# LSTM with residual, then a condition-generated low-rank GELU adapter

A Trainium2 kernel in raw Bass, and a series of changes to it. Each change is traced through the code, then its result is given.

The kernel runs a 256-step LSTM over 16 sequences in 32 blocks of 8 steps, and applies the adapter to finished blocks while later steps run. For each step the scalar engine copies the input projection from `seed` into the PSUM banks `z_bank[0]`, `z_bank[1]` and `o_bank`, the tensor engine adds the recurrent matmuls with `start=False`, the scalar engine takes the tanh of the gates, and the vector engine forms cell and hidden state and transposes the latter into `h_t`. The sync queue loads inputs, weights and seeds and stores the output, while GpSimd loads `b2_row`, builds most of the constants and adds `x_t` to `h_t` in `xp` or `xp_early`. During the first blocks the engines also make the low-rank adapter weights from `cond`. Each engine has its own instruction stream, and explicit semaphores, whose thresholds in the step loop mostly follow the step count `n` or the block index, order all sharing between them.

## The inputs

The reference program's inputs, by name, type and shape:

~~~text
x: float32 [16, 256, 256]
cond_1024: float32 [16, 256]
L0_cond_Wx: float32 [256, 1024]
L0_cond_Wh: float32 [256, 1024]
L0_cond_b: float32 [1024]
L1_cond_base_up: float32 [256, 256]
L1_cond_base_down: float32 [256, 256]
L1_cond_ln_gamma: float32 [256]
L1_cond_ln_beta: float32 [256]
L1_cond_W1: float32 [256, 256]
L1_cond_bias1: float32 [256]
L1_cond_W2: float32 [256, 8192]
L1_cond_bias2: float32 [8192]
~~~

## The kernel

This version passes the check below.

~~~python
from contextlib import ExitStack
import concourse.bass as bass
from concourse import mybir
F32 = mybir.dt.float32
ALU = mybir.AluOpType
ACT = mybir.ActivationFunctionType
AX = mybir.AxisListType
B, T, D, H = 16, 256, 256, 256
G = 4
P = 128
NQ, NM, C = 4, 2, 32
TB = 8
NBLK = T // TB
RANK = 8
GC = 3 * C
OC = NM * C
ZW = NM * GC + OC
OG = NM
XQ = NQ
XW = G * H // XQ
LN_EPS = 1e-5
QUARTERS = (1, 2, 0, 3)
W_STEPS = 6
EARLY = 3
N_PIECES = 8
PIECES = ((0, 0, 0, 2, 2, 4, 5, 7, 8), (0, 1, 2, 3, 4, 5, 6, 7, 8), (0, 1, 3, 4, 5, 6, 6, 6, 8))
EVACUATE_AT = (1, 3, 5, 7)
N_X = 4
WARM_UP = 4
def lstm_adapter(nc, x, cond, Wx, Wh, b, base_up, base_down, gamma, beta, W1, bias1, W2, bias2, out):
    ctx = ExitStack()
    with ctx:
        def sb(name, shape):
            return ctx.enter_context(nc.sbuf_tensor(name, shape, F32))
        def psum(name):
            return ctx.enter_context(nc.psum_tensor(name, [P, 512], F32))
        def sem(name):
            return ctx.enter_context(nc.semaphore(name))
        ident = sb("ident", [P, P])
        zeros = sb("zeros", [P, P])
        ones = sb("ones", [P, P])
        gelu_0 = sb("gelu_0", [1, 1])
        one_win = sb("one_win", [1, 3 * B])
        own_row = sb("own_row", [P, B])
        neg_half = sb("neg_half", [B, 1])
        b_row = sb("b_row", [1, G * H])
        wx = sb("wx", [P, NM, G * H])
        wh = sb("wh", [P, NM, G * H])
        b_all = sb("b_all", [P, G * H])
        down_raw = sb("down_raw", [P, NM, D])
        down = sb("down", [P, NM, D])
        up_raw = sb("up_raw", [P, NM, D])
        up_t = sb("up_t", [P, 2, D])
        a1_t = sb("a1_t", [P, D])
        b2_t = sb("b2_t", [P, D])
        b1_w = sb("b1_w", [P, 2, P])
        a2_w = sb("a2_w", [P, NM, P])
        c_in = sb("c_in", [B, D])
        c_gamma = sb("c_gamma", [B, D])
        c_beta = sb("c_beta", [B, D])
        c_mid = sb("c_mid", [B, D])
        c_sq = sb("c_sq", [B, D])
        c_norm = sb("c_norm", [B, D])
        c_stat = sb("c_stat", [B, 5])
        c_t = sb("c_t", [P, 2, B])
        w1 = sb("w1", [P, 2, D])
        b1_col = sb("b1_col", [P, 2])
        hid_win = sb("hid_win", [P, 2, 3 * B])
        w2_tiles = [sb(f"w2_{n}", [P, 2, D * RANK]) for n in range(3)]
        w2 = {q: w2_tiles[n % 3] for n, q in enumerate(QUARTERS)}
        b2_row = sb("b2_row", [1, 4, D * RANK])
        w_tmp = sb("w_tmp", [P, 2, D])
        x_nat = [sb(f"x_nat{i}", [P, D]) for i in range(2)]
        x_t = [sb(f"x_t{i}", [P, NM, P]) for i in range(N_X)]
        proj = [sb(f"proj{i}", [P, G * H]) for i in range(2)]
        seed = [sb(f"seed{i}", [P, TB, ZW]) for i in range(2)]
        h_first = sb("h_first", [P, NM, B])
        gates = [[sb(f"gates{i}_{m}", [P, GC + C]) for m in range(NM)] for i in range(2)]
        gate_o = sb("gate_o", [P, OC])
        prod = [sb(f"prod{m}", [P, 2 * C]) for m in range(NM)]
        tanc = [sb(f"tanc{m}", [P, C]) for m in range(NM)]
        hid = [sb(f"hid{m}", [P, C]) for m in range(NM)]
        h_t = [sb(f"h_t{i}", [P, NM, TB, 32]) for i in range(2)]
        xp = [sb(f"xp{i}", [P, NM, P]) for i in range(2)]
        xp_early = [sb(f"xp_early{i}", [P, NM, P]) for i in range(EARLY)]
        lanes = range(2)
        u_own = [sb(f"u_own{i}", [P, P]) for i in lanes]
        v_own = [sb(f"v_own{i}", [P, P]) for i in lanes]
        act_t = [sb(f"act_t{i}", [P, 2, P]) for i in lanes]
        y_t = [sb(f"y_t{i}", [P, NM, P]) for i in lanes]
        y_nat = [[sb(f"y_nat{lane}_{i}", [P, D]) for i in range(2)] for lane in lanes]
        z_bank = [psum(f"z{m}") for m in range(NM)]
        o_bank = psum("z_o")
        aux = psum("aux")
        out_bank = psum("out_bank")
        x_bank = [psum(f"x_bank{i}") for i in range(2)]
        mid_bank, up_bank = (aux, x_bank[0]), (out_bank, x_bank[1])
        consts_made = sem("consts_made")
        zeroed = sem("zeroed")
        w_loaded = {n: sem(f"{n}_loaded") for n in
                    ("wx_if", "wx_og", "wh", "b", "down", "up", "ln", "cond", "w1", "b2row")}
        w2_loaded = [sem(f"w2_loaded{q}") for q in range(4)]
        wx_ready, wh_ready = sem("wx_ready"), sem("wh_ready")
        b_psum = sem("b_psum")
        b_ready, down_ready = sem("b_ready"), sem("down_ready")
        bits_set = sem("bits_set")
        seeds_zeroed = sem("seeds_zeroed")
        h0_psum = sem("h0_psum")
        ln_step, ln_pow = sem("ln_step"), sem("ln_pow")
        cond_t_psum, cond_t_ready = sem("cond_t_psum"), sem("cond_t_ready")
        hidden_psum, hidden_ready = sem("hidden_psum"), sem("hidden_ready")
        up_psum, up_ready = sem("up_psum"), sem("up_ready")
        w_psum, w_copied = sem("w_psum"), sem("w_copied")
        wt_psum, wt_ready = sem("wt_psum"), sem("wt_ready")
        x_loaded = [sem(f"x_loaded{i}") for i in range(2)]
        xt_psum, xt_ready = sem("xt_psum"), sem("xt_ready")
        xz_psum, xz_ready = sem("xz_psum"), sem("xz_ready")
        seed_loaded = [sem(f"seed_loaded{i}") for i in range(2)]
        both = range(NM)
        seeded = [sem(f"seeded{m}") for m in both]
        seeded_o, zo_ready, gate_o_ready = sem("seeded_o"), sem("zo_ready"), sem("gate_o_ready")
        z_ready = [sem(f"z_ready{m}") for m in both]
        gates_ready = [sem(f"gates_ready{m}") for m in both]
        prod_ready = [sem(f"prod_ready{m}") for m in both]
        cell_ready = [sem(f"cell_ready{m}") for m in both]
        tanc_ready = [sem(f"tanc_ready{m}") for m in both]
        hid_ready = [sem(f"hid_ready{m}") for m in both]
        ht_ready = [sem(f"ht_ready{m}") for m in both]
        xp_ready = sem("xp_ready")
        u_psum, u_ready = ([sem(f"{n}{i}") for i in lanes] for n in ("u_psum", "u_ready"))
        mid_psum, act_ready = ([sem(f"{n}{i}") for i in lanes] for n in ("mid_psum", "act_ready"))
        v_psum, v_ready = ([sem(f"{n}{i}") for i in lanes] for n in ("v_psum", "v_ready"))
        out_psum, y_ready = ([sem(f"{n}{i}") for i in lanes] for n in ("out_psum", "y_ready"))
        yt_psum, y_copied = ([sem(f"{n}{i}") for i in lanes] for n in ("yt_psum", "y_copied"))
        stored = [[sem(f"stored{lane}_{i}") for i in range(2)] for lane in lanes]
        block = ctx.enter_context(nc.Block())
        def gate_cols(t, gate):
            quadrants = t[:, :].rearrange("p (j n) -> p j n", n=ZW)
            if gate == 2:
                return quadrants[:, :, NM * GC:ZW].rearrange("p j (m c) -> p m j c", c=C)
            place = {0: 0, 1: 1, 3: 2}[gate]
            return quadrants[:, :, 0:NM * GC].rearrange("p j (m g c) -> p g m j c", m=NM, c=C)[:, place]
        class Blk:
            def __init__(self, it, par, shift=0):
                self.k = it * 2 + par + shift
                self.par, self.turn, self.p = self.k % 2, self.k // 2, par
            def plus(self, n):
                return Blk(0, 0, self.k + n)
            def at_least(self, n):
                return self.k >= n
            def exists(self):
                return 0 <= self.k < NBLK
        def schedule(one_block):
            for pair in range(NBLK // 2):
                for par in range(2):
                    one_block(Blk(pair, par), pair < NBLK // 2 - 1)
        class Job:
            def __init__(self, blk, lane):
                self.blk, self.lane = blk, lane
                self.seq = blk.plus(-EARLY) if lane == 0 else blk
                self.xp = xp[blk.par] if lane == 0 else xp_early[blk.k]
        def follower(k):
            return Job(k.plus(-1), 0) if k.at_least(EARLY + 1) else None
        def early(k):
            n = k.k - (NBLK - 2)
            return Job(Blk(0, 0, n), 1) if 0 <= n < EARLY else None
        end = Blk(NBLK // 2, 0)
        last, last_early = follower(end), early(end)
        @block.sync
        def _(sp):
            def load_x(f):
                first = f.k * TB
                if f.at_least(2):
                    sp.wait_ge(xt_psum, f.k - 1)
                sp.dma_start(x_nat[f.par][:, :], x[:, first:first + TB, :]).then_inc(x_loaded[f.par], 16)
            def load_seed(f):
                consumed = f.k * TB - TB
                if f.at_least(2):
                    for gone in (*seeded, seeded_o):
                        sp.wait_ge(gone, consumed)
                else:
                    sp.wait_ge(seeds_zeroed, f.k + 1)
                sp.wait_ge(xz_ready, f.k * XQ + XQ)
                for j in range(NQ):
                    sp.dma_start(seed[f.par][32 * j:32 * j + B, :, :], proj[f.par][:, ZW * j:ZW * (j + 1)])\
                      .then_inc(seed_loaded[f.par], 16)
            def store_y(a):
                first = a.blk.k * TB
                sp.wait_ge(y_copied[a.lane], a.seq.k + 1)
                sp.dma_start(out[:, first:first + TB, :], y_nat[a.lane][a.seq.par][:, :])\
                  .then_inc(stored[a.lane][a.seq.par], 16)
            by_half = "(m p) n -> p m n"
            def load_cols(dst, src, lo, src_lo, n, name):
                sp.dma_start(dst[:, :, lo:lo + n], src.rearrange(by_half, m=NM)[:, :, src_lo:src_lo + n])\
                  .then_inc(w_loaded[name], 16)
            w2_q = W2.rearrange("(k p) (q n) -> q p k n", p=P, q=4)
            def load_w2(q):
                sp.dma_start(w2[q][:, :, :], w2_q[q]).then_inc(w2_loaded[q], 16)
            load_x(Blk(0, 0))
            sp.dma_start(b_row[:, :], b.rearrange("(a n) -> a n", a=1)).then_inc(w_loaded["b"], 16)
            load_cols(wx, Wx, 0, 0, 2 * H, "wx_if")
            load_cols(wx, Wx, 2 * H, 2 * H, 2 * H, "wx_og")
            sp.dma_start(c_in[:, :], cond).then_inc(w_loaded["cond"], 16)
            load_cols(wh, Wh, 2 * H, 3 * H, H, "wh")
            load_cols(wh, Wh, 0, 0, 2 * H, "wh")
            load_cols(wh, Wh, 3 * H, 2 * H, H, "wh")
            load_x(Blk(0, 1))
            sp.dma_start(c_gamma[:, :], gamma.partition_broadcast(B)).then_inc(w_loaded["ln"], 16)
            sp.dma_start(c_beta[:, :], beta.partition_broadcast(B)).then_inc(w_loaded["ln"], 16)
            load_seed(Blk(0, 0))
            load_x(Blk(0, 0, 2))
            sp.dma_start(w1[:, :, :], W1.rearrange("(k p) n -> p k n", p=P)).then_inc(w_loaded["w1"], 16)
            sp.dma_start(b1_col[:, :], bias1.rearrange("(k p) -> p k", p=P),
                         allow_slow_non_contiguous=True).then_inc(w_loaded["w1"], 16)
            load_cols(up_raw, base_up, 0, 0, D, "up")
            load_w2(QUARTERS[0])
            load_seed(Blk(0, 1))
            load_cols(down_raw, base_down, 0, 0, D, "down")
            def one_block(k, front):
                if k.plus(3).exists():
                    load_x(k.plus(3))
                if not k.at_least(1):
                    load_w2(QUARTERS[1])
                if front:
                    load_seed(k.plus(2))
                if not k.at_least(1):
                    load_w2(QUARTERS[2])
                if not k.at_least(2) and k.k == 1:
                    sp.wait_ge(w_psum, 1)
                    load_w2(QUARTERS[3])
                done = follower(k.plus(-1))
                if done and done.seq.exists():
                    store_y(done)
                if early(k):
                    store_y(early(k))
            schedule(one_block)
            store_y(follower(Blk(NBLK // 2 - 1, 1)))
            store_y(last_early)
            store_y(last)
            for lane, jobs in enumerate((NBLK - EARLY, EARLY)):
                for i in range(2):
                    sp.wait_ge(stored[lane][i], 16 * ((jobs + 1 - i) // 2))
        @block.scalar
        def _(act):
            act.wait_ge(zeroed, 1)
            act.activation(gelu_0[:, :], zeros[0:1, 0:1], ACT.Gelu)
            def evacuate_x(f):
                act.wait_ge(xt_psum, f.k + 1)
                if f.at_least(N_X):
                    act.wait_ge(xp_ready, (f.k - N_X + 1) * 2)
                act.activation(x_t[f.k % N_X][:, :, :],
                               aux[:, 0:NM * P].rearrange("p (m t) -> p m t", m=NM), ACT.Copy,
                               scale=2.0).then_inc(xt_ready, 1)
            def seed_bank(buf, s, m):
                act.activation(z_bank[m][:, 0:GC], seed[buf][:, s, GC * m:GC * (m + 1)], ACT.Copy)\
                   .then_inc(seeded[m], 1)
            def seed_o(buf, s):
                act.activation(o_bank[:, 0:OC], seed[buf][:, s, NM * GC:ZW], ACT.Copy).then_inc(seeded_o, 1)
            def gelu_mid(a):
                act.wait_ge(mid_psum[a.lane], a.seq.k + 1)
                if a.seq.at_least(1):
                    act.wait_ge(out_psum[a.lane], a.seq.k)
                act.activation(act_t[a.lane][:, :, :],
                               mid_bank[a.lane][:, 0:2 * P].rearrange("p (l t) -> p l t", l=2),
                               ACT.Gelu).then_inc(act_ready[a.lane], 1)
            def copy_y(a):
                act.wait_ge(yt_psum[a.lane], a.seq.k + 1)
                if a.seq.at_least(2):
                    act.wait_ge(stored[a.lane][a.seq.par], a.seq.turn * 16)
                act.activation(y_nat[a.lane][a.seq.par][:, :], up_bank[a.lane][:, 0:D], ACT.Copy).then_inc(y_copied[a.lane], 1)
            def make_weights(k, s):
                if k == 0 and s == 3:
                    act.wait_ge(w_loaded["w1"], 32)
                    act.wait_ge(hidden_psum, 1)
                    for i in range(2):
                        act.activation(hid_win[:, i, B:2 * B], aux[:, i * B:(i + 1) * B], ACT.Gelu,
                                       bias=b1_col[:, i:i + 1]).then_inc(hidden_ready, 1)
                if k == 0 and s in (4, 5):
                    act.wait_ge(up_psum, s - 3)
                    act.activation(up_t[:, s - 4, :], out_bank[:, 0:D], ACT.Copy).then_inc(up_ready, 1)
                if k >= 1 and ((k - 1) * TB + s) % W_STEPS == W_STEPS - 1:
                    n = ((k - 1) * TB + s) // W_STEPS
                    q = QUARTERS[n]
                    act.wait_ge(w_psum, n + 1)
                    src = out_bank[:, 0:D]
                    if q == 0:
                        ins = act.activation(a1_t[:, :], src, ACT.Copy)
                    elif q == 1:
                        ins = act.activation(w_tmp[:, 0, :], src, ACT.Copy)
                    elif q == 2:
                        ins = act.activation(w_tmp[:, 1, :], src, ACT.Copy, scale=0.5)
                    else:
                        ins = act.activation(b2_t[:, :], src, ACT.Copy)
                    ins.then_inc(w_copied, 1)
                if k == 2 and s in (2, 6):
                    n = s // 4
                    act.wait_ge(wt_psum, n + 1)
                    act.activation((b1_w, a2_w)[n][:, :, :], aux[:, 0:2 * P].rearrange("p (l t) -> p l t", l=2),
                                   ACT.Copy).then_inc(wt_ready, 1)
            def double_g(t, lo, ready):
                act.activation(t[:, :, lo:lo + H], t[:, :, lo:lo + H], ACT.Copy, scale=2.0).then_inc(ready, 1)
            evacuate_x(Blk(0, 0))
            act.wait_ge(w_loaded["wx_og"], 16)
            double_g(wx, 3 * H, wx_ready)
            evacuate_x(Blk(0, 1))
            act.wait_ge(w_loaded["wh"], 48)
            double_g(wh, 2 * H, wh_ready)
            act.wait_ge(bits_set, 1)
            act.wait_ge(seed_loaded[0], 16 * NQ)
            for m in both:
                seed_bank(0, 0, m)
            seed_o(0, 0)
            def one_block(k, front):
                a, e, done = follower(k), early(k), follower(k.plus(-1))
                for s in range(TB):
                    n = k.k * TB + (s + 1)
                    more = s < TB - 1 or front or k.p == 0
                    ahead, s_next = (k, s + 1) if s < TB - 1 else (k.plus(1), 0)
                    def gates_of(m):
                        act.wait_ge(z_ready[m], n)
                        act.activation(gates[s % 2][m][:, 0:GC], z_bank[m][:, 0:GC], ACT.Tanh,
                                       scale=0.25).then_inc(gates_ready[m], 1)
                    def tanh_o(m):
                        cols = slice(C * m, C * (m + 1))
                        return act.activation(gate_o[:, cols], o_bank[:, cols], ACT.Tanh, scale=0.25)
                    def tanh_cell(m):
                        act.wait_ge(cell_ready[m], n)
                        act.activation(tanc[m][:, :], gates[(s + 1) % 2][m][:, GC:GC + C], ACT.Tanh,
                                       scale=0.5).then_inc(tanc_ready[m], 1)
                    gates_of(0)
                    gates_of(1)
                    act.wait_ge(zo_ready, n)
                    tanh_o(0)
                    tanh_cell(0)
                    tanh_o(1).then_inc(gate_o_ready, 1)
                    if more:
                        act.wait_ge(gates_ready[0], n)
                        seed_bank(ahead.par, s_next, 0)
                    tanh_cell(1)
                    if more:
                        act.wait_ge(gates_ready[1], n)
                        seed_bank(ahead.par, s_next, 1)
                        act.wait_ge(gate_o_ready, n)
                        seed_o(ahead.par, s_next)
                    if s == TB - 2 and (front or k.p == 0):
                        ahead = k.plus(1)
                        act.wait_ge(seed_loaded[ahead.par], (ahead.turn + 1) * (16 * NQ))
                    if s == 0 and not k.at_least(1):
                        evacuate_x(k.plus(2))
                    if not k.at_least(EARLY + 1):
                        make_weights(k.k, s)
                    if s == 2 and e:
                        gelu_mid(e)
                    if s == 3 and a:
                        gelu_mid(a)
                    if s == 0 and done and done.seq.exists():
                        copy_y(done)
                    if s == 7 and e:
                        copy_y(e)
                    if s == (6 if a else 7) and k.plus(3).exists():
                        evacuate_x(k.plus(3))
            schedule(one_block)
            copy_y(follower(Blk(NBLK // 2 - 1, 1)))
            gelu_mid(last_early)
            gelu_mid(last)
            copy_y(last_early)
            copy_y(last)
        @block.tensor
        def _(pe):
            def transpose_x(f, halves):
                if 0 in halves:
                    pe.wait_ge(x_loaded[f.par], (f.turn + 1) * 16)
                for m in halves:
                    ins = pe.transpose(aux[:, m * P:(m + 1) * P], x_nat[f.par][:, m * P:(m + 1) * P], ident[:, :])
                if 1 in halves:
                    ins.then_inc(xt_psum, 1)
            def project(f, pieces):
                for i in pieces:
                    q, kc = i // 2, i % 2
                    if i == 0:
                        pe.wait_ge(xt_ready, f.k + 1)
                    if kc == 0 and not f.at_least(1):
                        if q == 0:
                            pe.wait_ge(w_loaded["wx_if"], 16)
                        if q == 1:
                            pe.wait_ge(b_ready, 3)
                        if q == 2:
                            pe.wait_ge(w_loaded["wx_og"], 16)
                        if q == 3:
                            pe.wait_ge(wx_ready, 1)
                    if kc == 0 and (f.at_least(1) or q >= 2):
                        pe.wait_ge(xz_ready, f.k * XQ + (q - 1))
                    ins = pe.matmul(x_bank[q % 2][:, 0:XW], x_t[f.k % N_X][:, kc, :], wx[:, kc, q * XW:(q + 1) * XW],
                                    start=(kc == 0), stop=(kc == 1))
                    if kc == 1:
                        ins.then_inc(xz_psum, 1)
            def down_rank(a):
                if a.lane == 0 and a.seq.at_least(1):
                    pe.wait_ge(v_ready[0], a.seq.k)
                pe.wait_ge(wt_ready, 2)
                pe.wait_ge(xp_ready, a.blk.k * 2 + 2)
                for m in both:
                    ins = pe.matmul(mid_bank[a.lane][:, 0:P], a2_w[:, m, :], a.xp[:, m, :],
                                    start=(m == 0), stop=(m == 1))
                ins.then_inc(u_psum[a.lane], 1)
            def down_full(a, parts):
                for i in parts:
                    l, part = divmod(i, 3)
                    if i == 0:
                        pe.wait_ge(w_copied, 4)
                        pe.wait_ge(down_ready, 1)
                        pe.wait_ge(u_ready[a.lane], a.seq.k + 1)
                    cols = slice(l * P, (l + 1) * P)
                    lhs, rhs = ((down[:, part, cols], a.xp[:, part, :]) if part < 2 else
                                (b2_t[:, cols], u_own[a.lane][:, :]))
                    ins = pe.matmul(mid_bank[a.lane][:, cols], lhs, rhs, start=(part == 0), stop=(part == 2))
                    if i == 5:
                        ins.then_inc(mid_psum[a.lane], 1)
            def up_rank(a):
                pe.wait_ge(act_ready[a.lane], a.seq.k + 1)
                for l in range(2):
                    ins = pe.matmul(mid_bank[a.lane][:, 0:P], b1_w[:, l, :], act_t[a.lane][:, l, :],
                                    start=(l == 0), stop=(l == 1))
                ins.then_inc(v_psum[a.lane], 1)
            def up_full(a, parts):
                for i in parts:
                    m, part = divmod(i, 3)
                    if i == 0:
                        if a.seq.at_least(1):
                            pe.wait_ge(y_copied[a.lane], a.seq.k)
                        pe.wait_ge(up_ready, 2)
                        pe.wait_ge(v_ready[a.lane], a.seq.k + 1)
                    cols = slice(m * P, (m + 1) * P)
                    lhs, rhs = ((up_t[:, part, cols], act_t[a.lane][:, part, :]) if part < 2 else
                                (a1_t[:, cols], v_own[a.lane][:, :]))
                    ins = pe.matmul(up_bank[a.lane][:, cols], lhs, rhs, start=(part == 0), stop=(part == 2))
                    if i == 5:
                        ins.then_inc(out_psum[a.lane], 1)
            def transpose_y(a, halves):
                if 0 in halves:
                    pe.wait_ge(y_ready[a.lane], a.seq.k + 1)
                for m in halves:
                    ins = pe.transpose(up_bank[a.lane][:, m * P:(m + 1) * P], y_t[a.lane][:, m, :], ident[:, :])
                if 1 in halves:
                    ins.then_inc(yt_psum[a.lane], 1)
            def make_weights(k, s):
                if k == 0 and s == 2:
                    pe.wait_ge(ln_step, 7)
                    pe.wait_ge(xt_ready, 3)
                    for i in range(2):
                        ins = pe.transpose(aux[:, i * B:(i + 1) * B], c_norm[:, i * P:(i + 1) * P], ident[0:B, 0:B])
                    ins.then_inc(cond_t_psum, 1)
                if k == 0 and s == 3:
                    pe.wait_ge(w_loaded["w1"], 32)
                    pe.wait_ge(cond_t_ready, 1)
                    for i in range(2):
                        for kc in range(2):
                            ins = pe.matmul(aux[:, i * B:(i + 1) * B], w1[:, kc, i * P:(i + 1) * P], c_t[:, kc, :],
                                            start=(kc == 0), stop=(kc == 1))
                    ins.then_inc(hidden_psum, 1)
                if k == 0 and s in (4, 5):
                    if s == 4:
                        pe.wait_ge(w_loaded["up"], 16)
                    else:
                        pe.wait_ge(up_ready, 1)
                    for m in both:
                        ins = pe.transpose(out_bank[:, m * P:(m + 1) * P], up_raw[:, m, (s - 4) * P:(s - 3) * P],
                                           ident[:, :])
                    ins.then_inc(up_psum, 1)
                if k >= 1:
                    n, i = divmod((k - 1) * TB + s, W_STEPS)
                    q, odd, part = QUARTERS[n], i // 3, i % 3
                    if n == 0 and i == 0:
                        pe.wait_ge(w_loaded["b2row"], 16)
                        pe.wait_ge(hidden_ready, 2)
                        pe.wait_ge(up_ready, 2)
                    elif i == 0:
                        pe.wait_ge(w_copied, n)
                    if i == 1:
                        pe.wait_ge(w2_loaded[q], 16)
                    window = slice((1 - odd) * B, (3 - odd) * B)
                    for j in range(NQ):
                        r = 2 * j + odd
                        if part == 0:
                            lhs, rhs = one_win[:, window], b2_row[:, q, :].rearrange("p (d r) -> p r d", r=RANK)[:, r, :]
                        else:
                            lhs = hid_win[:, part - 1, window]
                            rhs = w2[q][:, part - 1, :].rearrange("p (d r) -> p r d", r=RANK)[:, r, :]
                        ins = pe.matmul(out_bank[32 * j:32 * (j + 1), 0:D], lhs, rhs, start=(i == 0),
                                        stop=(i == W_STEPS - 1))
                    if i == W_STEPS - 1:
                        ins.then_inc(w_psum, 1)
                if k == 2 and s in (2, 6):
                    n = s // 4
                    pe.wait_ge(w_copied, n + 1)
                    if n == 0:
                        pe.wait_ge(xt_ready, k + 3)
                    else:
                        pe.wait_ge(wt_ready, 1)
                    for i in range(2):
                        ins = pe.transpose(aux[:, i * P:(i + 1) * P], w_tmp[:, n, i * P:(i + 1) * P], ident[:, :])
                    ins.then_inc(wt_psum, 1)
            pe.wait_ge(zeroed, 1)
            for i in range(WARM_UP):
                ins = pe.matmul((*z_bank, o_bank)[i % 3][:, 0:GC], zeros[:, :], zeros[:, 0:GC], start=True, stop=True)
            ins.then_inc(bits_set, 1)
            pe.wait_ge(consts_made, 6)
            transpose_x(Blk(0, 0), both)
            pe.wait_ge(w_loaded["b"], 16)
            for i, bank in enumerate((out_bank, x_bank[1])):
                pe.matmul(bank[:, :], ones[0:1, :], b_row[0:1, i * 2 * H:(i + 1) * 2 * H],
                          start=True, stop=True).then_inc(b_psum, 1)
            project(Blk(0, 0), range(N_PIECES))
            pe.wait_ge(w_loaded["cond"], 16)
            for m in both:
                ins = pe.transpose(out_bank[:, m * B:(m + 1) * B], c_in[:, m * P:(m + 1) * P], ident[0:B, 0:B])
            ins.then_inc(h0_psum, 1)
            transpose_x(Blk(0, 1), both)
            project(Blk(0, 1), range(N_PIECES // 2))
            pe.wait_ge(wh_ready, 1)
            def one_block(k, front):
                a, e, done, f = follower(k), early(k), follower(k.plus(-1)), k.plus(2)
                x_steps = (5, 6) if a else (7, 7)
                pieces = PIECES[2 if a else 1 if k.at_least(1) else 0]
                for s in range(TB):
                    n = k.k * TB + (s + 1)
                    if s > 0:
                        h_prev = h_t[k.par][:, :, s - 1, 0:B]
                    elif k.at_least(1):
                        h_prev = h_t[1 - k.par][:, :, TB - 1, 0:B]
                    else:
                        h_prev = h_first[:, :, 0:B]
                    order = ((0, 0), (0, 1), (1, 0), (1, 1), (0, OG), (1, OG))
                    for i, (kc, m) in enumerate(order):
                        if kc not in [other[0] for other in order[:i]]:
                            pe.wait_ge(ht_ready[kc], n)
                        if kc == 0:
                            pe.wait_ge(seeded_o if m == OG else seeded[m], n)
                        gates_of = wh[:, kc, :].rearrange("p (g u) -> p g u", g=G)
                        for j in range(NQ):
                            rows = slice(32 * j, 32 * j + B)
                            if m == OG:
                                dst = o_bank[rows, 0:OC].rearrange("p (m c) -> p m c", m=NM)
                                rhs = gates_of[:, G - 1, :].rearrange("p (m u) -> p m u", m=NM)[:, :, C * j:C * (j + 1)]
                            else:
                                unit = m * P + C * j
                                dst = z_bank[m][rows, 0:GC].rearrange("p (g c) -> p g c", c=C)
                                rhs = gates_of[:, 0:G - 1, unit:unit + C]
                            ins = pe.matmul(dst, h_prev[:, kc, :], rhs, start=False, stop=(kc == 1),
                                            skip_group_check=True)
                        if kc == 1:
                            ins.then_inc(zo_ready if m == OG else z_ready[m], 1)
                    if s == 0 and done and done.seq.exists():
                        transpose_y(done, (1,))
                    if s == 7 and not front and k.p == 1:
                        pe.wait_ge(v_ready[1], last_early.seq.k)
                        down_rank(last_early)
                    if s in x_steps and k.plus(3).exists():
                        if not k.at_least(1):
                            pe.wait_ge(hidden_ready, 2)
                        if k.at_least(EARLY - 1) and not k.at_least(EARLY):
                            pe.wait_ge(wt_ready, 2)
                        if a and s == x_steps[0]:
                            pe.wait_ge(v_ready[0], a.seq.k + 1)
                        transpose_x(k.plus(3), [m for m in both if x_steps[m] == s])
                    if a:
                        if s == 0:
                            if front:
                                pe.wait_ge(xt_ready, f.k + 1)
                            down_rank(a)
                        if s in (2, 3):
                            down_full(a, range(3 * s - 6, 3 * s - 3))
                        if s == 4:
                            up_rank(a)
                        if s in (5, 6):
                            up_full(a, range(3 * s - 15, 3 * s - 12))
                        if s == 7:
                            transpose_y(a, (0,))
                    if e:
                        if s == 0:
                            pe.wait_ge(xz_ready, NBLK * XQ)
                            down_rank(e)
                        if s in (1, 2):
                            down_full(e, range(0, 5) if s == 1 else range(5, 6))
                        if s == 3:
                            up_rank(e)
                        if s in (4, 5, 6):
                            up_full(e, range(2 * s - 8, 2 * s - 6))
                        if s == 7:
                            transpose_y(e, both)
                    if front:
                        if not k.at_least(1):
                            if s == 0:
                                transpose_x(f, both)
                            if s < 2:
                                project(Blk(0, 1), range(4 + 2 * s, 6 + 2 * s))
                        project(f, range(pieces[s], pieces[s + 1]))
                    if not k.at_least(EARLY + 1):
                        make_weights(k.k, s)
            schedule(one_block)
            transpose_y(follower(Blk(NBLK // 2 - 1, 1)), (1,))
            down_full(last_early, range(0, 4))
            down_rank(last)
            down_full(last_early, range(4, 6))
            down_full(last, range(0, 3))
            up_rank(last_early)
            down_full(last, range(3, 6))
            up_full(last_early, range(0, 3))
            up_rank(last)
            up_full(last_early, range(3, 6))
            up_full(last, range(6))
            transpose_y(last_early, both)
            transpose_y(last, both)
        @block.vector
        def _(dve):
            def evacuate_projection(f, q):
                dve.wait_ge(xz_psum, f.k * XQ + (q + 1))
                if q == 0 and f.at_least(2):
                    dve.wait_ge(seed_loaded[f.par], f.turn * (16 * NQ))
                units = "p (m j c) -> p m j c"
                dve.tensor_tensor(gate_cols(proj[f.par], q), x_bank[q % 2][:, 0:XW].rearrange(units, m=NM, c=C),
                                  b_all[:, q * XW:(q + 1) * XW].rearrange(units, m=NM, c=C), ALU.add)\
                   .then_inc(xz_ready, 1)
            def mask(bank, dst, done):
                dve.tensor_tensor(dst[:, :].rearrange("p (b t) -> p b t", b=B),
                                  bank[:, 0:P].rearrange("p (b t) -> p b t", b=B),
                                  own_row[:, :].unsqueeze(2).to_broadcast([P, B, TB]), ALU.mult).then_inc(done, 1)
            def mask_u(a):
                dve.wait_ge(u_psum[a.lane], a.seq.k + 1)
                mask(mid_bank[a.lane], u_own[a.lane], u_ready[a.lane])
            def mask_v(a):
                dve.wait_ge(v_psum[a.lane], a.seq.k + 1)
                mask(mid_bank[a.lane], v_own[a.lane], v_ready[a.lane])
            def add_residual(a):
                dve.wait_ge(out_psum[a.lane], a.seq.k + 1)
                dve.tensor_tensor(y_t[a.lane][:, :, :], a.xp[:, :, :],
                                  up_bank[a.lane][:, 0:NM * P].rearrange("p (m t) -> p m t", m=NM), ALU.add)\
                   .then_inc(y_ready[a.lane], 1)
            dve.memset(zeros[:, :], 0.0).then_inc(zeroed, 1)
            dve.memset(hid_win[:, :, :], 0.0).then_inc(zeroed, 1)
            for m in both:
                dve.memset(gates[0][m][:, GC:GC + C], 0.0).then_inc(zeroed, 1)
            dve.wait_ge(b_psum, 1)
            dve.tensor_scalar(b_all[:, 0:2 * H], out_bank[:, :], 2.0, None, ALU.mult).then_inc(b_ready, 1)
            dve.wait_ge(b_psum, 2)
            dve.tensor_scalar(b_all[:, 2 * H:3 * H], x_bank[1][:, 0:H], 2.0, None, ALU.mult).then_inc(b_ready, 1)
            dve.tensor_scalar(b_all[:, 3 * H:4 * H], x_bank[1][:, H:2 * H], 4.0, None, ALU.mult).then_inc(b_ready, 1)
            dve.wait_ge(b_ready, 3)
            for q in range(XQ):
                evacuate_projection(Blk(0, 0), q)
            dve.wait_ge(h0_psum, 1)
            for m in both:
                dve.tensor_scalar(h_first[:, m, :], out_bank[:, m * B:(m + 1) * B], 2.0, None, ALU.mult)\
                   .then_inc(ht_ready[m], 1)
            dve.wait_ge(w_loaded["cond"], 16)
            dve.reduce_sum(c_stat[:, 0:1], c_in[:, :], AX.X).then_inc(ln_step, 1)
            dve.wait_ge(ln_step, 1)
            dve.tensor_scalar(c_stat[:, 1:2], c_stat[:, 0:1], -1.0 / D, None, ALU.mult).then_inc(ln_step, 1)
            dve.wait_ge(ln_step, 2)
            dve.tensor_scalar(c_mid[:, :], c_in[:, :], c_stat[:, 1:2], None, ALU.add).then_inc(ln_step, 1)
            dve.wait_ge(ln_step, 3)
            dve.tensor_tensor(c_sq[:, :], c_mid[:, :], c_mid[:, :], ALU.mult).then_inc(ln_step, 1)
            dve.wait_ge(ln_step, 4)
            dve.reduce_sum(c_stat[:, 2:3], c_sq[:, :], AX.X).then_inc(ln_step, 1)
            dve.wait_ge(ln_step, 5)
            dve.tensor_scalar(c_stat[:, 3:4], c_stat[:, 2:3], 1.0 / D, LN_EPS, ALU.mult, ALU.add).then_inc(ln_step, 1)
            for q in range(2):
                evacuate_projection(Blk(0, 1), q)
            dve.wait_ge(consts_made, 2)
            dve.reduce_sum(own_row[:, :], ident[:, :].rearrange("p (r b) -> p b r", b=B), AX.X).then_inc(zeroed, 1)
            def cell_products(s, m, n):
                now = gates[s % 2][m]
                dve.wait_ge(gates_ready[m], n)
                dve.scalar_tensor_tensor(prod[m][:, :], now[:, 0:2 * C], 1.0, now[:, 2 * C:4 * C],
                                         ALU.add, ALU.mult).then_inc(prod_ready[m], 1)
            def new_cell(s, m, n):
                dve.wait_ge(prod_ready[m], n)
                dve.scalar_tensor_tensor(gates[(s + 1) % 2][m][:, GC:GC + C], prod[m][:, C:2 * C], 0.5,
                                         prod[m][:, 0:C], ALU.mult, ALU.add).then_inc(cell_ready[m], 1)
            def new_hidden(s, m, n):
                dve.wait_ge(tanc_ready[m], n)
                dve.scalar_tensor_tensor(hid[m][:, :], gate_o[:, C * m:C * (m + 1)], 1.0, tanc[m][:, :],
                                         ALU.add, ALU.mult).then_inc(hid_ready[m], 1)
            def transpose_hidden(k, s, m, n):
                dve.wait_ge(hid_ready[m], n)
                dve.transpose(h_t[k.par][:, m, s, :], hid[m][:, :]).then_inc(ht_ready[m], 1)
            def make_weights(k, s):
                if k == 0 and s == 0:
                    dve.wait_ge(ln_pow, 1)
                    dve.wait_ge(w_loaded["ln"], 32)
                    dve.scalar_tensor_tensor(c_sq[:, :], c_mid[:, :], c_stat[:, 4:5], c_gamma[:, :],
                                             ALU.mult, ALU.mult).then_inc(ln_pow, 1)
                if k == 0 and s == 1:
                    dve.wait_ge(ln_pow, 2)
                    dve.tensor_tensor(c_norm[:, :], c_sq[:, :], c_beta[:, :], ALU.add).then_inc(ln_step, 1)
                if k == 0 and s == 2:
                    dve.wait_ge(cond_t_psum, 1)
                    dve.tensor_copy(c_t[:, :, :], aux[:, 0:2 * B].rearrange("p (k b) -> p k b", k=2))\
                       .then_inc(cond_t_ready, 1)
                if k == 1 and s == 0:
                    dve.wait_ge(w_loaded["down"], 16)
                    dve.tensor_scalar(down[:, :, :], down_raw[:, :, :], 0.5, None, ALU.mult).then_inc(down_ready, 1)
            def one_block(k, front):
                a, e, f = follower(k), early(k), k.plus(2)
                for s in range(TB):
                    n = k.k * TB + (s + 1)
                    if s == 0 and k.at_least(2):
                        dve.wait_ge(xp_ready, k.k * 2 - 2)
                    cell_products(s, 0, n)
                    new_cell(s, 0, n)
                    cell_products(s, 1, n)
                    new_cell(s, 1, n)
                    new_hidden(s, 0, n)
                    transpose_hidden(k, s, 0, n)
                    if s == 7 and not front and k.p == 1:
                        mask_u(last_early)
                    new_hidden(s, 1, n)
                    transpose_hidden(k, s, 1, n)
                    if s == 0 and a:
                        mask_u(a)
                    if s == 0 and e:
                        mask_u(e)
                    if s == 3 and e:
                        mask_v(e)
                    if s == 4 and a:
                        mask_v(a)
                    if s == 6 and a:
                        add_residual(a)
                    if s == 6 and e:
                        add_residual(e)
                    if not k.at_least(1) and s < 2:
                        evacuate_projection(Blk(0, 1), 2 + s)
                    if front and k.at_least(1) and s in EVACUATE_AT:
                        evacuate_projection(f, EVACUATE_AT.index(s))
                    if not k.at_least(1) and s in (2, 5, 6, 7):
                        evacuate_projection(f, max(0, s - 4))
                    if not k.at_least(EARLY + 1):
                        make_weights(k.k, s)
            schedule(one_block)
            mask_u(last)
            mask_v(last_early)
            mask_v(last)
            add_residual(last_early)
            add_residual(last)
        @block.gpsimd
        def _(pool):
            pool.memset(ident[:, :], 0.0).then_inc(consts_made, 1)
            pool.wait_ge(consts_made, 1)
            pool.affine_select(out=ident[:, :], in_=ident[:, :], compare_op=ALU.not_equal, fill=1.0, base=0,
                               pattern=[[-1, P]], channel_multiplier=1).then_inc(consts_made, 1)
            pool.memset(neg_half[:, :], -0.5).then_inc(consts_made, 1)
            pool.memset(one_win[:, :], 0.0).then_inc(consts_made, 1)
            pool.wait_ge(consts_made, 4)
            pool.memset(one_win[:, B:2 * B], 1.0).then_inc(consts_made, 1)
            pool.memset(ones[:, :], 1.0).then_inc(consts_made, 1)
            def add_h(k):
                pool.wait_ge(xt_ready, k.k + 1)
                dst = xp[k.par] if k.at_least(EARLY) else xp_early[k.k]
                if k.at_least(EARLY + 2):
                    pool.wait_ge(y_ready[0], k.k - EARLY - 1)
                for m in both:
                    pool.wait_ge(ht_ready[m], k.k * TB + (TB + 1))
                    tokens = "p (b t) -> p b t"
                    pool.tensor_tensor(dst[:, m, :].rearrange(tokens, b=B),
                                       x_t[k.k % N_X][:, m, :].rearrange(tokens, b=B),
                                       h_t[k.par][:, m, :, 0:B].rearrange("p t b -> p b t"), ALU.add)\
                        .then_inc(xp_ready, 1)
            pool.dma_start(b2_row[:, :, :], bias2.rearrange("(a q n) -> a q n", a=1, q=4)).then_inc(w_loaded["b2row"], 16)
            for i in range(2):
                pool.memset(seed[i][:, :, :], 0.0).then_inc(seeds_zeroed, 1)
            pool.wait_ge(ln_step, 6)
            pool.tensor_tensor(c_stat[:, 4:5], c_stat[:, 3:4], neg_half[:, :], ALU.pow).then_inc(ln_pow, 1)
            def one_block(k, front):
                add_h(k)
            schedule(one_block)
_INS = ["x", "cond_1024", "L0_cond_Wx", "L0_cond_Wh", "L0_cond_b", "L1_cond_base_up", "L1_cond_base_down",
        "L1_cond_ln_gamma", "L1_cond_ln_beta", "L1_cond_W1", "L1_cond_bias1", "L1_cond_W2", "L1_cond_bias2"]
def kernel(**inputs):
    import numpy as _np
    import concourse.bacc as _bacc
    from concourse import mybir as _mybir
    from concourse.bass_utils import run_bass_kernel_spmd as _run
    nc = _bacc.Bacc("TRN2", target_bir_lowering=False, num_devices=1)
    arrays, args = {}, []
    for name in _INS:
        a = _np.ascontiguousarray(inputs[name])
        arrays[f"in_{name}"] = a
        args.append(nc.dram_tensor(f"in_{name}", a.shape, _mybir.dt.from_np(a.dtype), kind="ExternalInput").ap())
    args.append(nc.dram_tensor("out_0", (B, T, D), F32, kind="ExternalOutput").ap())
    lstm_adapter(nc, *args)
    r = _run(nc, [arrays], core_ids=[0])
    return r.results[0]["out_0"]
~~~

## The check

Each version is built for the chip and then run in the instruction-level simulator with its race detector on. The run must end, and the outputs must be finite and agree with the reference within bounds. A version can fail by a data race (a PSUM bank conflict among them), a semaphore race, a deadlock, NaN or inf, wrong values, a read of memory that it has not written, or a refusal by the build. The simulator fills memory that was never written with NaN and refuses most reads of bytes that still belong to an earlier tile.

## Change 1, to the kernel above

~~~diff
--- before.py
+++ after.py
@@ -500,7 +500,7 @@
                     for i in range(2):
                         ins = pe.transpose(aux[:, i * P:(i + 1) * P], w_tmp[:, n, i * P:(i + 1) * P], ident[:, :])
                     ins.then_inc(wt_psum, 1)
-            pe.wait_ge(zeroed, 1)
+            pe.wait_ge(zeroed, 2)
             for i in range(WARM_UP):
                 ins = pe.matmul((*z_bank, o_bank)[i % 3][:, 0:GC], zeros[:, :], zeros[:, 0:GC], start=True, stop=True)
             ins.then_inc(bits_set, 1)
~~~

The tensor engine's wait before its warm-up matmuls now asks for `zeroed` at 2 instead of 1. Two things are to be checked: whether `zeroed` reaches 2 through vector instructions that depend on nothing the tensor engine issues after this wait, and whether the memset of `zeros` is complete whenever `zeroed` stands at 2 or more.

The vector stream opens with `dve.memset(zeros[:, :], 0.0).then_inc(zeroed, 1)` and `dve.memset(hid_win[:, :, :], 0.0).then_inc(zeroed, 1)`. The two memsets on `gates[0][m]` follow and take `zeroed` to 4. The first wait in that stream is `dve.wait_ge(b_psum, 1)`, which stands after all four. The tensor engine raises `b_psum` only after its warm-up, but none of the four increments lies behind that wait. So `zeroed` reaches 2 with no help from the tensor engine, and no circle forms.

The warm-up matmuls read `zeros[:, :]` and `zeros[:, 0:GC]`, so the first memset must be among the increments that make up the 2. The Trainium skill's page "PSUM — Partial Sum Buffer" calls the VectorE queue strict FIFO and says that an increment attached to an engine instruction fires on its completion. The first two increments are therefore those of `zeros` and `hid_win`, and `zeros` is fully written when the wait opens. The matmuls then write zeros into the three banks and raise `bits_set` to 1, the value the scalar engine waits for.

Verdict: it passes the check.

Result: the version passed the check.

## Change 2, on top of change 1

~~~diff
--- before.py
+++ after.py
@@ -242,7 +242,7 @@
                     sp.wait_ge(stored[lane][i], 16 * ((jobs + 1 - i) // 2))
         @block.scalar
         def _(act):
-            act.wait_ge(zeroed, 1)
+            act.wait_ge(zeroed, 2)
             act.activation(gelu_0[:, :], zeros[0:1, 0:1], ACT.Gelu)
             def evacuate_x(f):
                 act.wait_ge(xt_psum, f.k + 1)
@@ -460,7 +460,7 @@
                     ins.then_inc(hidden_psum, 1)
                 if k == 0 and s in (4, 5):
                     if s == 4:
-                        pe.wait_ge(w_loaded["up"], 16)
+                        pe.wait_ge(w_loaded["up"], 32)
                     else:
                         pe.wait_ge(up_ready, 1)
                     for m in both:
@@ -698,7 +698,7 @@
                     dve.tensor_copy(c_t[:, :, :], aux[:, 0:2 * B].rearrange("p (k b) -> p k b", k=2))\
                        .then_inc(cond_t_ready, 1)
                 if k == 1 and s == 0:
-                    dve.wait_ge(w_loaded["down"], 16)
+                    dve.wait_ge(w_loaded["down"], 16 * NM)
                     dve.tensor_scalar(down[:, :, :], down_raw[:, :, :], 0.5, None, ALU.mult).then_inc(down_ready, 1)
             def one_block(k, front):
                 a, e, f = follower(k), early(k), k.plus(2)
~~~

Three thresholds are raised: the scalar engine's first wait on `zeroed` to 2, and the waits on `w_loaded["up"]` and `w_loaded["down"]` to 32. Two things are to be checked: whether `zeroed` reaches 2 without any work the scalar engine does after its wait, and whether the DMAs that fill `up_raw` and `down_raw` raise their semaphores to 32 in all.

The memsets of `zeros` and `hid_win` head the vector stream with no wait before them, and each adds 1 to `zeroed`. The scalar engine's wait for 2 opens without any work of its own.

`load_cols` issues one `sp.dma_start` with `.then_inc(w_loaded[name], 16)`. Its only call for "up" is `load_cols(up_raw, base_up, 0, 0, D, "up")`: the `NM` halves travel in that one DMA, so the semaphore ends at 16. In block 0, step 4, the tensor engine stops at `pe.wait_ge(w_loaded["up"], 32)`, ahead of the transposes that raise `up_psum`.

The scalar engine, in the same step, waits for `up_psum` at 1 and never issues step 5's `gates_of(0)`. `gates_ready[0]` stays at 5, and the vector engine's step 5 needs 6. `ht_ready[0]` stays at 1 + 5 = 6, while `add_h` on GpSimd needs 9 for block 0. Nothing else raises the "up" semaphore, so every stream stays parked. The wait on `w_loaded["down"]` has the same fault, 16 against 32, but stands in block 1, which the vector engine never reaches.

Verdict: it deadlocks.

Result: the version deadlocked.

~~~text
DeadlockException: Deadlock detected!
simulate(): machine quiescent with 35 timeline(s) still parked — deadlock:
  core 0 I-14337: parked on SemWait { wait: SyncWait { sync_type: semaphore, id: 151, ant_name: Some("gates_ready0"), wait_mode: sem_ge_imm, wait_value: Some(6), wait_reg: None }, receive_overhead_ns: 7 }
  core 0 I-14339: parked on DeviceAcquire { device: Engine { engine: DVE, component: WAIT_STAGE }, role: OTHER, parts: DeviceParts { mask: 65535, mode: 0 } }
  core 0 I-14341: parked on DeviceAcquire { device: Engine { engine: DVE, component: WAIT_STAGE }, role: OTHER, parts: DeviceParts { mask: 65535, mode: 0 } }
  core 0 I-14343: parked on DeviceAcquire { device: Engine { engine: DVE, component: WAIT_STAGE }, role: OTHER, parts: DeviceParts { mask: 65535, mode: 0 } }
[cut]
~~~

## Change 3, to the kernel above

~~~diff
--- before.py
+++ after.py
@@ -341,6 +341,7 @@
                         act.wait_ge(gates_ready[1], n)
                         seed_bank(ahead.par, s_next, 1)
                         act.wait_ge(gate_o_ready, n)
+                        act.wait_ge(ht_ready[1], n + 1)
                         seed_o(ahead.par, s_next)
                     if s == TB - 2 and (front or k.p == 0):
                         ahead = k.plus(1)
@@ -530,7 +531,7 @@
                         h_prev = h_t[1 - k.par][:, :, TB - 1, 0:B]
                     else:
                         h_prev = h_first[:, :, 0:B]
-                    order = ((0, 0), (0, 1), (1, 0), (1, 1), (0, OG), (1, OG))
+                    order = ((0, 0), (1, 0), (0, 1), (1, 1), (0, OG), (1, OG))
                     for i, (kc, m) in enumerate(order):
                         if kc not in [other[0] for other in order[:i]]:
                             pe.wait_ge(ht_ready[kc], n)
~~~

The scalar engine now waits for `ht_ready[1]` at `n + 1` before `seed_o`, and the tensor engine finishes `z_bank[0]` before starting `z_bank[1]`. Two things are to be checked: whether `ht_ready[1]` reaches `n + 1` without work the scalar engine issues after that wait, and whether in the new `order` each bank's matmuls still follow the `seeded` and `ht_ready` waits they need.

`ht_ready[1]` gets 1 from `h_first` and 1 per step from `transpose_hidden(k, s, 1, n)`, so step `n` brings it to `n + 1`. That transpose waits for `hid_ready[1]`, and `new_hidden` for `tanc_ready[1]`, which `tanh_cell(1)` raises. The scalar engine issues `tanh_o(0)`, `tanh_o(1)` and both `tanh_cell` calls ahead of the new wait. What the vector engine queues at the end of earlier steps, such as `mask_v(a)` or `evacuate_projection`, rests on tensor and scalar work that is issued no later than those steps. The vector engine's one extra wait between the two hidden halves, `mask_u(last_early)`, falls in the last step, where `more` is false and the new wait is absent. No circle forms.

In the new `order`, (0, 0) waits for `ht_ready[0]` and `seeded[0]`, and (1, 0) for `ht_ready[1]`. Then (0, 1) waits for `seeded[1]` and (0, OG) for `seeded_o`; both `kc` values are already covered. Each bank still gets `kc` 0 before `kc` 1, onto its seed. The Trainium skill's page "TensorE: Matmul & The Clock Gate" says that MATMULs complete in program order, so `z_ready[m]` and `zo_ready`, attached to the last `kc` 1 matmul, cover the whole bank before the Tanh reads it.

Verdict: it passes the check.

Result: the version passed the check.
